# A change to a kernel

A Trainium2 kernel in Tile for eight cores. Each change is traced through the code before it is run; then its result is given, and at the end why.

## The inputs

From the reference program:

~~~python
kernel_name = 'mk_sandwich_d2_jaxref_r8_e1bb50'
~~~

The reference program's inputs, by name, type and shape, before any split over the cores:

~~~text
L0_attn_data: bfloat16 [2, 1024, 128]
L0_attn_W_qkv: bfloat16 [128, 3072]
L0_attn_b_qkv: bfloat16 [3072]
L0_attn_W_out: bfloat16 [1024, 128]
L0_attn_b_out: bfloat16 [128]
L0_ffn_enc_W: bfloat16 [128, 256]
L0_ffn_enc_b: bfloat16 [256]
L0_ffn_s2c_W: bfloat16 [256, 64]
L0_ffn_s2c_b: bfloat16 [64]
L0_ffn_rW1: bfloat16 [64, 64]
L0_ffn_rb1: bfloat16 [64]
L0_ffn_rW2: bfloat16 [64, 8]
L0_ffn_rb2: bfloat16 [8]
L0_ffn_We1: bfloat16 [8, 64, 128]
L0_ffn_be1: bfloat16 [8, 128]
L0_ffn_We2: bfloat16 [8, 128, 64]
L0_ffn_be2: bfloat16 [8, 64]
L0_ffn_c2s_W: bfloat16 [64, 256]
L0_ffn_c2s_b: bfloat16 [256]
L0_ffn_dec_W: bfloat16 [256, 128]
L0_ffn_dec_b: bfloat16 [128]
L0_ffn_ln_g: bfloat16 [128]
L0_ffn_ln_b: bfloat16 [128]
L1_attn_w_qkv: bfloat16 [384, 128]
L1_attn_b_qkv: bfloat16 [384]
L1_attn_w_o: bfloat16 [128, 128]
L1_attn_b_o: bfloat16 [128]
L1_ffn_Wr: bfloat16 [128, 8]
L1_ffn_W1: bfloat16 [8, 128, 512]
L1_ffn_b1: bfloat16 [8, 512]
L1_ffn_W2: bfloat16 [8, 512, 128]
L1_ffn_b2: bfloat16 [8, 128]
~~~

## The kernel

This version passes the check below.

~~~python
import numpy as np
import ml_dtypes
import concourse.bass as bass
import concourse.tile as tile
from concourse import mybir
F32 = mybir.dt.float32
BF = mybir.dt.bfloat16
HF = mybir.dt.float16
I32 = mybir.dt.int32
U32 = mybir.dt.uint32
AF = mybir.ActivationFunctionType
ALU = mybir.AluOpType
AX = mybir.AxisListType
PSUM = bass.MemoryType.PSUM
def input_shard_spec():
    return {"L0_attn_data": ("core_a", None, None)}
SAFE = 60.0
def kernel(tc, ins, outs):
    nc = tc.nc
    out = outs[0]
    x = ins["L0_attn_data"]
    eye = np.eye(128, dtype=np.float32)
    hm = (np.arange(128)[:, None] % 8 == np.arange(128)[None, :] % 8).astype(np.float32)
    c_ident = nc.inline_tensor(eye.astype(np.float16), name="own_ident")
    blk = (np.arange(128)[:, None] // 32 == np.arange(4)[None, :]).astype(np.float32)
    c_misc = nc.inline_tensor(np.concatenate([eye, hm, blk], axis=1).astype(ml_dtypes.bfloat16), name="own_misc")
    with (
        tc.tile_pool(name="wp", bufs=1) as wp,
        tc.tile_pool(name="wk", bufs=2) as wk,
        tc.tile_pool(name="sm", bufs=4) as sm,
    ):
        def row1(ap):
            return ap.rearrange("(a n) -> a n", a=1)
        xk = wp.tile([128, 8, 128], BF, name="xk")
        xs = x[0].rearrange("(p b) d -> p b d", p=128)
        for hh, eng in ((0, nc.sync), (1, nc.scalar)):
            eng.dma_start(out=xk[:, hh * 4:hh * 4 + 4, :], in_=xs[:, hh * 4:hh * 4 + 4, :])
        pid = nc.partition_id()
        grp = pid // 4
        qi = pid % 4
        wqkv = wp.tile([128, 3, 256], BF, name="wqkv")
        nc.sync.dma_start(
            out=wqkv[:],
            in_=ins["L0_attn_W_qkv"][:, :].rearrange("d (s c) -> d s c", s=3)[:, :, bass.ds(qi * 256, 256)],
        )
        ident = wp.tile([128, 128], HF, name="ident")
        nc.sync.dma_start(out=ident[:], in_=c_ident[:, :])
        bq = ins["L0_attn_b_qkv"]
        bcolb = wp.tile([128, 2], BF, name="bcolb")
        nc.sync.dma_start(out=bcolb[:], in_=bq[0:1024].rearrange("(n w) -> w n", w=128)[:, bass.ds(qi * 2, 2)])
        bvb = wp.tile([128, 4, 64], BF, name="bvb")
        nc.sync.dma_start(
            out=bvb[:].rearrange("p h d -> p (h d)"), in_=row1(bq[2048:3072])[:, bass.ds(qi * 256, 256)].to_broadcast([128, 256]),
        )
        dum = wp.tile([1, 4], F32, name="dum")
        ones = wp.tile([1, 256], BF, name="ones")
        nc.gpsimd.memset(ones[:], 1.0)
        wrm = wp.tile([128, 512], HF, name="wrm")
        nc.gpsimd.memset(wrm[:], 0.0)
        vA = wp.tile([128, 8, 4, 65], HF, name="vA")
        nc.gpsimd.memset(vA[:, :, :, 64:65], 1.0)
        nc.scalar.activation(dum[0:1, 0:1], ones[0:1, 0:1], AF.Exp)
        mhalf = wp.tile([128, 4], F32, name="mhalf")
        nc.gpsimd.memset(mhalf[:], -0.5)
        wout = wp.tile([128, 2, 128], BF, name="wout")
        wo_all = ins["L0_attn_W_out"][:, :].rearrange("(j p) d -> p j d", p=128)
        nc.sync.dma_start(out=wout[:], in_=wo_all[:, bass.ds(qi * 2, 2), :])
        misc = wp.tile([128, 260], BF, name="misc")
        nc.sync.dma_start(out=misc[:], in_=c_misc[:, :])
        identb = misc[:, 0:128]
        hmask = misc[:, 128:256]
        blk32 = misc[:, 256:260]
        xo = wp.tile([128, 2, 128], BF, name="xo")
        nc.sync.dma_start(
            out=xo[:],
            in_=x[0].rearrange("(p q b) d -> p q b d", p=128, q=4)[:, bass.ds(qi, 1), :, :],
        )
        rows = wp.tile([1, 2048], BF, name="rows")
        ro = {}
        o = 0
        def addrow(key, ap, n):
            nonlocal o
            ro[key] = (o, n)
            nc.sync.dma_start(out=rows[0:1, o:o + n], in_=ap)
            o += n
        def R(key, i=0, w=None):
            a, n = ro[key]
            w = n if w is None else w
            return rows[0:1, a + i * w:a + i * w + w]
        addrow("b_out", row1(ins["L0_attn_b_out"][:]), 128)
        addrow("enc_b", row1(ins["L0_ffn_enc_b"][:]), 256)
        addrow("s2c_b", row1(ins["L0_ffn_s2c_b"][:]), 64)
        addrow("be2", ins["L0_ffn_be2"][:, :].rearrange("(a e) m -> a (e m)", a=1), 512)
        addrow("c2s_b", row1(ins["L0_ffn_c2s_b"][:]), 256)
        addrow("dec_b", row1(ins["L0_ffn_dec_b"][:]), 128)
        addrow("b1qkv", row1(ins["L1_attn_b_qkv"][:]), 384)
        addrow("b_o", row1(ins["L1_attn_b_o"][:]), 128)
        b2 = wp.tile([128, 128], BF, name="b2")
        g32 = wp.tile([128, 2, 32], HF, name="g32")
        encw = wp.tile([128, 256], BF, name="encw")
        s2cw = wp.tile([128, 2, 64], BF, name="s2cw")
        rw1 = wp.tile([128, 64], BF, name="rw1")
        rw2 = wp.tile([65, 8], BF, name="rw2")
        we1 = wp.tile([128, 8, 128], BF, name="we1")
        we2 = wp.tile([128, 8, 64], BF, name="we2")
        c2sw = wp.tile([128, 256], BF, name="c2sw")
        decw = wp.tile([128, 2, 128], BF, name="decw")
        lng = wp.tile([128, 2, 128], BF, name="lng")
        wqkv1 = wp.tile([128, 3, 128], BF, name="wqkv1")
        wo1 = wp.tile([128, 128], BF, name="wo1")
        wr = wp.tile([128, 8], BF, name="wr")
        w1 = wp.tile([128, 8, 512], HF, name="w1")
        w1a = wp.tile([128, 8, 512], BF, name="w1a")
        w1b = wp.tile([128, 8, 512], BF, name="w1b")
        w2 = wp.tile([128, 8, 4, 128], BF, name="w2")
        send = wp.tile([128, 8, 258], HF, name="send")
        recv = wp.tile([128, 8, 258], HF, name="recv")
        wall = wp.tile([128, 3072], BF, name="wall")
        woall = wp.tile([64, 16, 128], BF, name="woall")
        ball = wp.tile([1, 3072], BF, name="ball")
        def late_loads():
            q = nc.sync
            for t in (rw1, we1):
                nc.gpsimd.memset(t[64:128], 0.0)
            q.dma_start(out=wall[:], in_=ins["L0_attn_W_qkv"][:, :])
            q.dma_start(out=woall[:], in_=ins["L0_attn_W_out"][:, :].rearrange("(h p) d -> p h d", p=64))
            q.dma_start(out=ball[:], in_=row1(bq[:]))
            q.dma_start(out=encw[:], in_=ins["L0_ffn_enc_W"][:, :])
            q.dma_start(out=s2cw[:], in_=ins["L0_ffn_s2c_W"][:, :].rearrange("(j p) d -> p j d", p=128))
            q.dma_start(out=rw1[0:64, :], in_=ins["L0_ffn_rW1"][:, :])
            q.dma_start(out=rw1[64:65, :], in_=row1(ins["L0_ffn_rb1"][:]))
            q.dma_start(out=rw2[0:64, :], in_=ins["L0_ffn_rW2"][:, :])
            q.dma_start(out=rw2[64:65, :], in_=row1(ins["L0_ffn_rb2"][:]))
            q.dma_start(out=we1[0:64, :, :], in_=ins["L0_ffn_We1"][:, :, :].rearrange("e m h -> m e h"))
            q.dma_start(out=we1[64:65, :, :].rearrange("a e h -> a (e h)"), in_=ins["L0_ffn_be1"][:, :].rearrange("(a e) h -> a (e h)", a=1))
            q.dma_start(out=we2[:], in_=ins["L0_ffn_We2"][:, :, :].rearrange("e h m -> h e m"))
            for a in range(2):
                q.dma_start(out=c2sw[a * 64:(a + 1) * 64, :], in_=ins["L0_ffn_c2s_W"][:, :])
            q.dma_start(out=decw[:], in_=ins["L0_ffn_dec_W"][:, :].rearrange("(j p) d -> p j d", p=128))
            for i, k in enumerate(("L0_ffn_ln_g", "L0_ffn_ln_b")):
                q.dma_start(out=lng[:, i, :], in_=row1(ins[k][:]).to_broadcast([128, 128]))
            q.dma_start(out=wqkv1[:], in_=ins["L1_attn_w_qkv"][:, :].rearrange("(j p) d -> p j d", p=128))
            q.dma_start(out=wo1[:], in_=ins["L1_attn_w_o"][:, :])
            q.dma_start(out=wr[:], in_=ins["L1_ffn_Wr"][:, :])
            W1 = ins["L1_ffn_W1"]
            q.dma_start(out=w1a[1:128, :, :], in_=W1[:, 1:128, :].rearrange("e d h -> d e h"))
            q.dma_start(out=w1a[0:1, :, :].rearrange("a e h -> a (e h)"), in_=ins["L1_ffn_b1"][:, :].rearrange("(a e) h -> a (e h)", a=1))
            nc.gpsimd.memset(ct[64:128, :], 0.0)
            nc.gpsimd.memset(ct[64:65, :], 1.0)
            nc.gpsimd.memset(rt[64:65, :], 1.0)
            nc.gpsimd.memset(g32[:], 0.0)
            nc.gpsimd.memset(b2[:], 0.0)
            for k in range(4):
                q.dma_start(out=b2[k * 32:k * 32 + 8, :], in_=ins["L1_ffn_b2"][:, :])
            nc.gpsimd.memset(w1b[0:1, :, :], 0.0)
            q.dma_start(out=w1b[1:128, :, :], in_=W1[:, 0:1, :].rearrange("e a h -> a e h").to_broadcast([127, 8, 512]))
            for e in range(8):
                nc.gpsimd.tensor_tensor(w1[:, e, :], w1a[:, e, :], w1b[:, e, :], ALU.subtract)
            q.dma_start(out=w2[:], in_=ins["L1_ffn_W2"][:, :, :].rearrange("e (n p) d -> p e n d", p=128))
        ct = wp.tile([128, 256], HF, name="ct")
        rt = wp.tile([65, 256], HF, name="rt")
        iota = wp.tile([128, 8], U32, name="iota")
        nc.gpsimd.iota(iota[:], [[1, 8]], base=0, channel_multiplier=0)
        def moments(src, n, tag):
            st = sm.tile([128, n, 6], F32, name="st_" + tag)
            mv = sm.tile([128, n, 2], F32, name="mv_" + tag)
            for b in range(n):
                nc.vector.bn_stats(st[:, b, :], src(b))
            for b in range(n):
                nc.vector.bn_aggr(mv[:, b, :], st[:, b, :])
            return mv
        def rsqrt(var, n, tag):
            rs = sm.tile([128, n], F32, name="rs_" + tag)
            v = sm.tile([128, n], F32, name="v_" + tag)
            nc.vector.tensor_scalar(v[:], var, 1e-5, None, ALU.add)
            nc.gpsimd.tensor_tensor(rs[:], v[:], mhalf[:, 0:n], ALU.pow)
            return rs
        def stats(src, n, tag):
            mv = moments(src, n, tag)
            return mv, rsqrt(mv[:, :, 1], n, tag)
        def norm(dst, src, mv, rs, b):
            nc.vector.tensor_scalar(dst, src, mv[:, b, 0:1], rs[:, b:b + 1], ALU.subtract, ALU.mult)
        ET = mybir.EngineType
        order = tc.manual_schedule(engines={ET.PE, ET.Activation, ET.DVE, ET.Pool})
        order.__enter__()
        pool_y = tc.tile_pool(name="psY", bufs=1, space=PSUM)
        psY = pool_y.__enter__()
        with (
            tc.tile_pool(name="psS", bufs=2, space=PSUM) as psS,
            tc.tile_pool(name="psO", bufs=1, space=PSUM) as psO,
            tc.tile_pool(name="psP", bufs=2, space=PSUM) as psP,
            tc.tile_pool(name="pp", bufs=3) as pp,
        ):
            def keep_warm(n):
                t = psP.tile([128, 512], F32, name="warm0", tag="p")
                for i in range(n):
                    nc.tensor.matmul(t[:], wrm[:, 0:128], wrm[:])
            xnT = wp.tile([128, 1024], HF, name="xnT")
            keep_warm(9)
            st01 = [stats(lambda b: xk[:, g * 4 + b, :], 4, "a%d" % g) for g in range(2)]
            bcol = wp.tile([128, 2], F32, name="bcol")
            nc.gpsimd.tensor_copy(bcol[:], bcolb[:])
            nc.gpsimd.memset(send[:], 0.0)
            qT = wp.tile([128, 4, 2, 256], HF, name="qT")
            kT = wp.tile([128, 2, 1024], HF, name="kT")
            def proj_k(j, g, eng):
                k_ps = psP.tile([128, 512], F32, name="k_ps", tag="p")
                nc.tensor.matmul(k_ps[:], wqkv[:, 1, j * 128:(j + 1) * 128], xnT[:, g * 512:(g + 1) * 512])
                if eng == 0:
                    nc.scalar.copy(kT[:, j, g * 512:(g + 1) * 512], k_ps[:])
                else:
                    nc.vector.tensor_copy(kT[:, j, g * 512:(g + 1) * 512], k_ps[:])
            xns, tps = [], []
            for g in range(2):
                mv, rs = st01[g]
                xn = wp.tile([128, 4, 128], HF, name="xn%d" % g)
                nmr = sm.tile([128, 1], F32, name="nmr%d" % g)
                nc.vector.scalar_tensor_tensor(nmr[:], mv[:, 3, 0:1], -1.0, rs[:, 3:4], ALU.mult, ALU.mult)
                for b in range(3):
                    norm(xn[:, b, :], xk[:, g * 4 + b, :], mv, rs, b)
                nc.scalar.activation(xn[:, 3, :], xk[:, g * 4 + 3, :], AF.Identity, bias=nmr[:], scale=rs[:, 3:4])
                tp = psP.tile([128, 512], HF, name="tp", tag="p")
                for b in (0, 1, 3, 2):
                    if g == 1 and b == 3:
                        proj_k(0, 0, 0)
                    nc.tensor.transpose(tp[:, b * 128:(b + 1) * 128], xn[:, b, :], ident[:])
                if g == 0:
                    keep_warm(4)
                    nc.scalar.copy(xnT[:, 0:512], tp[:])
                else:
                    nc.vector.tensor_copy(xnT[:, 512:1024], tp[:])
            def chunk(c):
                return (qi + (1 + c)) % 4 if c < 3 else qi
            def proj_q(c, j):
                q_ps = psP.tile([128, 256], F32, name="q_ps", tag="p")
                nc.tensor.matmul(q_ps[:], wqkv[:, 0, j * 128:(j + 1) * 128], xnT[:, bass.ds(chunk(c) * 256, 256)])
                nc.vector.tensor_scalar(qT[:, c, j, :], q_ps[:], bcol[:, j:j + 1], None, ALU.add)
            def proj_v(k2):
                ps, tag = ((psY, "yps"), (psO, "ops"), (psP, "p"), (psP, "p"))[k2]
                v_ps = ps.tile([128, 2, 4, 64], F32, name="v_ps", tag=tag)
                for k in range(2):
                    kb = k2 * 2 + k
                    nc.tensor.matmul(v_ps[:, k, :, :], xnT[:, kb * 128:(kb + 1) * 128], wqkv[:, 2, :])
                nc.vector.tensor_tensor(
                    vA[:, k2 * 2:k2 * 2 + 2, :, 0:64], v_ps[:], bvb[:].unsqueeze(1).to_broadcast([128, 2, 4, 64]), ALU.add,
                )
            S, P, O, Y, ON, OT = {}, {}, {}, {}, {}, {}
            def emit_S(g, dummies=0):
                u, cc = divmod(g, 4)
                c, j = divmod(u, 2)
                t = S[g] = psS.tile([128, 2, 2, 256], F32, name="S")
                for i in range(dummies):
                    nc.tensor.matmul(t[:, 0, :, :].rearrange("p k q -> p (k q)"), wrm[:, 0:128], wrm[:])
                for k in range(2):
                    kb = cc * 2 + k
                    for h in range(2):
                        nc.tensor.matmul(
                            t[:, h, k, :],
                            kT[h * 64:(h + 1) * 64, j, kb * 128:(kb + 1) * 128],
                            qT[h * 64:(h + 1) * 64, c, j, :],
                        )
            def emit_exp(g):
                u, cc = divmod(g, 4)
                if cc == 0:
                    P[u] = pp.tile([128, 2, 8, 256], BF, name="P")
                nc.scalar.activation(P[u][:, :, cc * 2:cc * 2 + 2, :], S.pop(g)[:], AF.Exp, scale=0.125)
            def emit_AV(g):
                u, cc = divmod(g, 4)
                c, j = divmod(u, 2)
                if cc == 0:
                    O[u] = psO.tile([128, 4, 65], F32, name="ops", tag="ops")
                for k in range(2):
                    kb = cc * 2 + k
                    for h in range(2):
                        for qb in range(2):
                            nc.tensor.matmul(
                                O[u][:, qb * 2 + h, :],
                                P[u][:, h, kb, qb * 128:(qb + 1) * 128],
                                vA[:, kb, j * 2 + h, :],
                                start=(kb == 0 and h == 0 and qb == 0), stop=(kb == 7), skip_group_check=True,
                            )
            def post1(u):
                ops = O.pop(u)
                ri = sm.tile([128, 4], F32, name="ri")
                nc.vector.reciprocal(ri[:], ops[:, :, 64])
                on = ON[u] = wk.tile([128, 4, 64], HF, name="on")
                nc.vector.tensor_tensor(on[:], ops[:, :, 0:64], ri[:].unsqueeze(2).to_broadcast([128, 4, 64]), ALU.mult)
            def post2(u, ps=None, tag="p"):
                on = ON.pop(u)
                tp = (ps or psP).tile([128, 256], HF, name="otp", tag=tag)
                for qb in range(2):
                    nc.tensor.transpose(tp[:, qb * 128:(qb + 1) * 128], on[:, qb * 2:qb * 2 + 2, :].rearrange("p a b -> p (a b)"), ident[:])
                oT = OT[u] = wk.tile([128, 256], HF, name="oT")
                nc.vector.tensor_copy(oT[:], tp[:])
            def post3(u):
                c, j = divmod(u, 2)
                oT = OT.pop(u)
                if j == 0:
                    Y[c] = psY.tile([128, 2, 128], F32, name="yps", tag="yps")
                for qb in range(2):
                    nc.tensor.matmul(
                        Y[c][:, qb, :], oT[:, qb * 128:(qb + 1) * 128], wout[:, j, :],
                        start=(j == 0 and qb == 0), stop=(j == 1), skip_group_check=True,
                    )
                if j == 1 and c < 3:
                    nc.vector.tensor_copy(
                        send[:, bass.ds(grp * 4 + chunk(c), 1), 0:256].rearrange("p a f -> p (a f)"),
                        Y[c][:].rearrange("p a b -> p (a b)"),
                    )
            mq = wp.tile([128, 4, 2], F32, name="mq")
            mm = wp.tile([128, 4], F32, name="mm")
            def bound_q(c):
                nc.vector.tensor_reduce(mq[:, c, :], qT[:, c, :, :], axis=AX.X, op=ALU.max, apply_absolute_value=True)
            mk = wp.tile([128, 2, 2], F32, name="mk")
            def bound_k(j, i):
                nc.vector.tensor_reduce(
                    mk[:, i, j:j + 1], kT[:, j, i * 512:(i + 1) * 512], axis=AX.X, op=ALU.max, apply_absolute_value=True,
                )
            hsel = wp.tile([128, 2], F32, name="hsel")
            nc.gpsimd.memset(hsel[:], 0.0)
            nc.gpsimd.memset(hsel[0:64, 0:1], 1.0)
            nc.gpsimd.memset(hsel[64:128, 1:2], 1.0)
            onec = wp.tile([128, 1], F32, name="onec")
            nc.gpsimd.memset(onec[:], 1.0)
            msq = wp.tile([128, 2, 4], F32, name="msq")
            def bound1():
                nc.vector.tensor_reduce(mm[:, 0:2], mq[:].rearrange("p c j -> p j c"), axis=AX.X, op=ALU.max)
                nc.vector.tensor_tensor(mm[:, 2:4], mk[:, 0, :], mk[:, 1, :], ALU.max)
                for i in range(2):
                    nc.vector.scalar_tensor_tensor(msq[:, i, :], mm[:], hsel[:, i:i + 1], mm[:], ALU.mult, ALU.mult)
            def bound2():
                nrm = psP.tile([1, 2, 4], F32, name="nrm", tag="p")
                nc.tensor.matmul(nrm[:].rearrange("a i c -> a (i c)"), onec[:], msq[:].rearrange("p i c -> p (i c)"))
                qn = sm.tile([1, 2, 2], F32, name="qn")
                nc.vector.tensor_copy(qn[:], nrm[:, :, 0:2])
                prod = sm.tile([1, 2, 2], F32, name="prod")
                nc.vector.tensor_tensor(prod[:], qn[:], nrm[:, :, 2:4], ALU.mult)
                ok = sm.tile([1, 4], F32, name="okf")
                nc.vector.tensor_scalar(ok[:], prod[:].rearrange("a i c -> a (i c)"), (8.0 * SAFE) ** 2, None, ALU.is_le)
                allok = sm.tile([1, 1], F32, name="allok")
                nc.vector.tensor_reduce(allok[:], ok[:], axis=AX.X, op=ALU.min)
                nc.vector.tensor_scalar(
                    send[0:1, :, 256:257].rearrange("a s f -> a (s f)"), allok[:].to_broadcast([1, 8]), -1.0, 1.0, ALU.mult, ALU.add,
                )
            def add_recv():
                yf = Y[3][:].rearrange("p a b -> p (a b)")
                for b in range(2):
                    nc.tensor.matmul(Y[3][:, b, :], ones[0:1, 0:128], R("b_out"), start=False, stop=False, skip_group_check=True)
                for s in range(4):
                    nc.tensor.matmul(
                        yf, ident[:], recv[:, bass.ds(grp * 4 + s, 1), 0:256].rearrange("p a f -> p (a f)"),
                        start=False, stop=False, skip_group_check=True,
                    )
            def exchange():
                with tc.collective(replica_groups=[list(range(8))], shared_outs=[recv[:]], sems=1) as cc:
                    (rsem,) = cc.sems
                    cc.remote_dma_broadcast_einops(recv[:], send[:], remote_sem=rsem, rearrange="R p S f -> S p R f")
                    cc.wait_inc(rsem, 16, acquire=[recv[:]])
            w1T = wp.tile([128, 3, 128], BF, name="w1T")
            woT = wp.tile([128, 128], BF, name="woT")
            wop = wp.tile([128, 128], BF, name="wop")
            def prep_l1():
                tw = psP.tile([128, 3, 128], BF, name="tw", tag="p")
                for s in range(3):
                    nc.tensor.transpose(tw[:, s, :], wqkv1[:, s, :], identb)
                nc.scalar.copy(w1T[:], tw[:])
                nc.gpsimd.tensor_copy(wop[:].rearrange("d (j h) -> d h j", h=8), wo1[:].rearrange("d (h j) -> d h j", h=8))
                two = psP.tile([128, 128], BF, name="two", tag="p")
                nc.tensor.transpose(two[:], wop[:], identb)
                nc.scalar.copy(woT[:], two[:])
            nmx = wp.tile([128, 2], F32, name="nmx")
            vxe = wp.tile([128, 2], F32, name="vxe")
            xo64 = wp.tile([128, 2, 128], F32, name="xo64")
            def stats_xo():
                mvx = moments(lambda b: xo[:, b, :], 2, "xo")
                nc.vector.tensor_scalar(nmx[:], mvx[:, :, 0], -1.0, None, ALU.mult)
                nc.vector.tensor_scalar(vxe[:], mvx[:, :, 1], 1e-5, None, ALU.add)
                nc.vector.tensor_scalar(xo64[:], xo[:], 1.0 / 64, None, ALU.mult)
            fill = {g: [] for g in range(40)}
            proj_q(0, 0)
            proj_k(0, 1, 0)
            proj_v(0)
            proj_v(1)
            emit_S(0)
            emit_S(1)
            proj_q(0, 1)
            proj_k(1, 0, 1)
            fill[0] += [lambda: proj_k(1, 1, 1), late_loads]
            fill[1] += [lambda: proj_v(2)]
            fill[2] += [lambda: proj_v(3)]
            av = {30: 31}
            for a in range(30):
                av[a] = a // 2 * 2 + 2
            for u in range(7):
                fill[4 * u + 4] += [lambda u=u: post1(u)]
                fill[4 * u + 6] += [lambda u=u: post2(u)]
                fill[4 * u + 8 if u < 6 else 31] += [lambda u=u: post3(u)]
            for c, st in ((1, 4), (2, 12), (3, 20)):
                fill[st] += [lambda c=c: proj_q(c, 0)]
                fill[st + 2] += [lambda c=c: proj_q(c, 1)]
            for st, j, i in ((11, 0, 0), (13, 0, 1), (14, 1, 0), (15, 1, 1)):
                fill[st] += [lambda j=j, i=i: bound_k(j, i)]
            for st, c in ((17, 0), (19, 1), (21, 2), (22, 3)):
                fill[st] += [lambda c=c: bound_q(c)]
            fill[23] += [bound1]
            fill[26] += [bound2]
            fill[27] += [stats_xo]
            fill[28] += [exchange]
            for g in range(32):
                emit_exp(g)
                first = g < 6
                if first:
                    emit_S(g + 2)
                for f in fill[g] if g < 4 else []:
                    f()
                for a in range(31):
                    if av[a] == g:
                        emit_AV(a)
                for f in fill[g] if g >= 4 else []:
                    f()
                if not first and g < 30:
                    emit_S(g + 2)
            emit_AV(31)
            flag = wp.tile([1, 1], I32, name="flag")
            nc.vector.tensor_reduce(flag[:], recv[0:1, :, 256], axis=AX.X, op=ALU.max)
            post1(7)
            prep_l1()
            add_recv()
            yps = Y[3]
        unsafe = nc.values_load(
            flag[0:1, 0:1], min_val=0, max_val=1, skip_runtime_bounds_check_because="the flag is a maximum over zeros and ones",
        )
        with tc.If(unsafe != 0):
            with (
                tc.tile_pool(name="fbS", bufs=1, space=PSUM) as fbS,
                tc.tile_pool(name="fbP", bufs=2, space=PSUM) as fbP,
                tc.tile_pool(name="fbO", bufs=1, space=PSUM) as fbO,
                tc.tile_pool(name="fbs", bufs=2) as fbs,
                tc.tile_pool(name="fb1", bufs=1) as fb1,
            ):
                nc.vector.memset(ON[7][:], 0.0)
                for b in range(2):
                    nc.tensor.matmul(yps[:, b, :], ones[0:1, 0:128], R("b_out"), start=(b == 0), stop=False, skip_group_check=True)
                with tc.For_i(0, 16) as h:
                    qh = fb1.tile([64, 256], F32, name="qh")
                    kh = fb1.tile([64, 1024], F32, name="kh")
                    vh = fb1.tile([128, 8, 64], BF, name="vh")
                    t = fbP.tile([64, 256], F32, name="fq", tag="f")
                    nc.tensor.matmul(t[:], ball[0:1, bass.ds(h * 64, 64)], ones[0:1, :], start=True, stop=False)
                    nc.tensor.matmul(t[:], wall[:, bass.ds(h * 64, 64)], xnT[:, bass.ds(qi * 256, 256)], start=False, stop=True)
                    nc.vector.tensor_copy(qh[:], t[:])
                    for g in range(2):
                        t = fbP.tile([64, 512], F32, name="fk", tag="f")
                        nc.tensor.matmul(t[:], wall[:, bass.ds(h * 64 + 1024, 64)], xnT[:, g * 512:(g + 1) * 512])
                        nc.vector.tensor_copy(kh[:, g * 512:(g + 1) * 512], t[:])
                    t = fbP.tile([128, 8, 64], F32, name="fv", tag="f")
                    for kb in range(8):
                        nc.tensor.matmul(t[:, kb, :], ones[0:1, 0:128], ball[0:1, bass.ds(h * 64 + 2048, 64)], start=True, stop=False)
                        nc.tensor.matmul(t[:, kb, :], xnT[:, kb * 128:(kb + 1) * 128], wall[:, bass.ds(h * 64 + 2048, 64)], start=False, stop=True)
                    nc.vector.tensor_copy(vh[:], t[:])
                    for b in range(2):
                        sc = fbS.tile([128, 1024], F32, name="fsc")
                        for g in range(2):
                            nc.tensor.matmul(sc[:, g * 512:(g + 1) * 512], qh[:, b * 128:(b + 1) * 128], kh[:, g * 512:(g + 1) * 512])
                        mx = fbs.tile([128, 1], F32, name="fmx")
                        nc.vector.tensor_reduce(mx[:], sc[:], axis=AX.X, op=ALU.max)
                        nm = fbs.tile([128, 1], F32, name="fnm")
                        nc.vector.tensor_scalar(nm[:], mx[:], -0.125, None, ALU.mult)
                        pr = fbs.tile([128, 1024], HF, name="fpr")
                        ssum = fbs.tile([128, 1], F32, name="fsum")
                        nc.scalar.activation(pr[:], sc[:], AF.Exp, bias=nm[:], scale=0.125, accum_out=ssum[:])
                        ri = fbs.tile([128, 1], F32, name="fri")
                        nc.vector.reciprocal(ri[:], ssum[:])
                        pt = fbs.tile([128, 8, 128], HF, name="fpt")
                        for g in range(2):
                            t = fbP.tile([128, 4, 128], HF, name="ftp", tag="f")
                            for kb in range(4):
                                nc.tensor.transpose(t[:, kb, :], pr[:, (g * 4 + kb) * 128:(g * 4 + kb + 1) * 128], ident[:])
                            nc.vector.tensor_copy(pt[:, g * 4:g * 4 + 4, :], t[:])
                        o = fbO.tile([128, 64], F32, name="fo")
                        for kb in range(8):
                            nc.tensor.matmul(o[:], pt[:, kb, :], vh[:, kb, :], start=(kb == 0), stop=(kb == 7))
                        on = fbs.tile([128, 64], HF, name="fon")
                        nc.vector.tensor_scalar(on[:], o[:], ri[:], None, ALU.mult)
                        t = fbP.tile([64, 128], HF, name="fot", tag="f")
                        nc.tensor.transpose(t[:], on[:], ident[:])
                        ot = fbs.tile([64, 128], HF, name="fotS")
                        nc.vector.tensor_copy(ot[:], t[:])
                        nc.tensor.matmul(
                            yps[:, b, :], ot[:], woall[:, bass.ds(h, 1), :].rearrange("p a d -> p (a d)"),
                            start=False, stop=False, skip_group_check=True,
                        )
        if True:
            nc.scalar.activation(dum[0:1, 1:2], ones[0:1, 0:1], AF.Sigmoid)
            n4 = wp.tile([128, 2, 128], HF, name="n4")
            nc.gpsimd.memset(n4[:, :, 0:1], 1.0)
            def warm(t, n, src=None):
                src = wrm if src is None else src
                for i in range(n):
                    nc.tensor.matmul(t, src[:, 0:t.shape[0]], src[:, 0:t.shape[1]])
            def mid(y, base, tag, n=None, during=None):
                X, nm, ve, X64 = base
                mv = moments(lambda b: y[:, b, :], 2, tag)
                def col(name):
                    return sm.tile([128, 2], F32, name=name + "_" + tag)
                v, rs, rv, nmu, cov, vv, ve2, rs2, nm2 = [col(k) for k in ("v", "rs", "rv", "nmu", "cov", "vv", "ve", "rs2", "nm2")]
                nc.vector.tensor_scalar(v[:], mv[:, :, 1], 1e-5, None, ALU.add)
                nc.gpsimd.tensor_tensor(rs[:], v[:], mhalf[:, 0:2], ALU.pow)
                nc.vector.tensor_scalar(nmu[:], mv[:, :, 0], -1.0, None, ALU.mult)
                nc.vector.reciprocal(rv[:], v[:])
                junk = wk.tile([128, 2, 128], BF, name="junk")
                def covar(b):
                    nc.vector.scalar_tensor_tensor(
                        junk[:, b, :], y[:, b, :], mv[:, b, 0:1], X64[:, b, :], ALU.subtract, ALU.mult, accum_out=cov[:, b:b + 1],
                    )
                covar(0)
                nc.vector.tensor_tensor(vv[:], mv[:, :, 1], rv[:], ALU.mult)
                covar(1)
                if during is not None:
                    during(junk[:].rearrange("p b d -> p (b d)"))
                nc.vector.tensor_tensor(vv[:], vv[:], ve[:], ALU.add)
                for b in range(2):
                    nc.vector.scalar_tensor_tensor(ve2[:, b:b + 1], cov[:, b:b + 1], rs[:, b:b + 1], vv[:, b:b + 1], ALU.mult, ALU.add)
                nc.gpsimd.tensor_tensor(rs2[:], ve2[:], mhalf[:, 0:2], ALU.pow)
                for b in range(2):
                    nc.vector.scalar_tensor_tensor(nm2[:, b:b + 1], nmu[:, b:b + 1], rs[:, b:b + 1], nm[:, b:b + 1], ALU.mult, ALU.add)
                xx = wp.tile([128, 2, 128], F32, name="x_" + tag)
                for b in range(2):
                    nc.vector.scalar_tensor_tensor(xx[:, b, :], y[:, b, :], rs[:, b:b + 1], X[:, b, :], ALU.mult, ALU.add)
                last = n is not None
                lo = 1 if last else 0
                if last:
                    x64 = wk.tile([128, 2, 128], F32, name="xc")
                    for b in range(2):
                        nc.scalar.activation(x64[:, b, :], xx[:, b, :], AF.Identity, bias=nm2[:, b:b + 1])
                if n is None:
                    n = wk.tile([128, 2, 128], HF, name="n_" + tag)
                for b in range(2):
                    nc.vector.tensor_scalar(n[:, b, lo:], xx[:, b, lo:], nm2[:, b:b + 1], rs2[:, b:b + 1], ALU.add, ALU.mult)
                if not last:
                    x64 = wk.tile([128, 2, 128], F32, name="x64_" + tag)
                    nc.scalar.activation(x64[:], xx[:], AF.Copy, scale=1.0 / 64)
                return (xx, nm2, ve2, x64), n, rs2
        def transposed(ps, n, tag, fill=None):
            tp = ps.tile([128, 256], HF, name="tp_" + tag, tag="a")
            nT = wk.tile([128, 256], HF, name="nT_" + tag)
            for b in range(2):
                nc.tensor.transpose(tp[:, b * 128:(b + 1) * 128], n[:, b, :], ident[:])
            nc.vector.tensor_copy(nT[:], tp[:])
            if fill is not None:
                warm(fill, 3)
            return nT
        def gates(lg, dt, tag, sigmoid, between=lambda: None):
            mx = sm.tile([128, 2, 8], F32, name="mx_" + tag)
            ix = sm.tile([128, 2, 8], U32, name="ix_" + tag)
            for b in range(2):
                nc.vector.max(mx[:, b, :], lg[:, b, :])
            d = sm.tile([128, 2], F32, name="d_" + tag)
            nc.vector.scalar_tensor_tensor(d[:], mx[:, :, 0], -1.0, mx[:, :, 1], ALU.mult, ALU.subtract)
            for b in range(2):
                nc.vector.max_index(ix[:, b, :], mx[:, b, :], lg[:, b, :])
            if not sigmoid:
                nc.vector.tensor_scalar(d[:], d[:], 0.5, None, ALU.mult)
            t = sm.tile([128, 2, 8], F32, name="t_" + tag)
            between()
            for b in range(2):
                nc.scalar.activation(
                    t[:, b, :], lg[:, b, :], AF.Sigmoid if sigmoid else AF.Tanh, bias=d[:, b:b + 1], scale=2.0 if sigmoid else 1.0,
                )
            e = sm.tile([128, 2, 2, 8], F32, name="e_" + tag)
            nc.vector.tensor_tensor(
                e[:], iota[:].unsqueeze(1).unsqueeze(1).to_broadcast([128, 2, 2, 8]),
                ix[:, :, 0:2].unsqueeze(3).to_broadcast([128, 2, 2, 8]), ALU.is_equal,
            )
            m = sm.tile([128, 2, 8], F32, name="m_" + tag)
            nc.vector.tensor_tensor(m[:], e[:, :, 0, :], e[:, :, 1, :], ALU.add)
            g = sm.tile([128, 2, 8], dt, name="g_" + tag)
            if sigmoid:
                nc.vector.tensor_tensor(g[:], t[:], m[:], ALU.mult)
            else:
                nc.vector.tensor_scalar(m[:], m[:], 0.5, None, ALU.mult)
                nc.vector.scalar_tensor_tensor(g[:], t[:], 1.0, m[:], ALU.add, ALU.mult)
            return g
        on1 = ones[0:1, 0:128]
        with (
            tc.tile_pool(name="psA", bufs=2, space=PSUM) as psA,
            tc.tile_pool(name="psB", bufs=2, space=PSUM) as psB,
            tc.tile_pool(name="psH", bufs=2, space=PSUM) as psH,
            tc.tile_pool(name="psW2", bufs=1, space=PSUM) as psW,
        ):
            wt = psW.tile([128, 256], F32, name="warm_c")
            post2(7, psA, "a")
            warm(wt[:], 4)
            post3(7)
            warm(wt[:], 7)
            enc = [psB.tile([128, 256], F32, name="enc%d" % i, tag="b") for i in range(2)]
            for i in range(2):
                nc.tensor.matmul(enc[i][:], R("enc_b", i, 128), ones[0:1, :], start=True, stop=False)
            sp = [wk.tile([128, 256], HF, name="sp%d" % i) for i in range(2)]
            eos = []
            for hf in range(2):
                eo = psH.tile([128, 2, 4, 64], F32, name="eo", tag="h")
                for b in range(2):
                    nc.tensor.matmul(eo[:, b, :, :], on1, R("be2", hf, 256), start=(b == 0), stop=False, skip_group_check=True)
                eos.append(eo)
            ct_ps = psA.tile([64, 256], F32, name="ct_ps", tag="a")
            nc.tensor.matmul(ct_ps[:], R("s2c_b"), ones[0:1, :], start=True, stop=False)
            b1, n2, _ = mid(yps, (xo, nmx, vxe, xo64), "a", during=lambda t: warm(wt[:], 9, t))
            n2T = transposed(psA, n2, "c", wt[:])
            for i in range(2):
                nc.tensor.matmul(enc[i][:], encw[:, i * 128:(i + 1) * 128], n2T[:], start=False, stop=True)
                nc.scalar.activation(sp[i][:], enc[i][:], AF.Sigmoid)
            warm(wt[:], 3)
            for i in range(2):
                nc.tensor.matmul(ct_ps[:], s2cw[:, i, :], sp[i][:], start=False, stop=(i == 1))
            nc.vector.tensor_copy(ct[0:64, :], ct_ps[:])
            r_ps = psA.tile([64, 256], F32, name="r_ps", tag="a")
            warm(wt[:], 5)
            nc.tensor.matmul(r_ps[:], rw1[:], ct[:])
            nc.scalar.activation(rt[0:64, :], r_ps[:], AF.Tanh)
            hT = wk.tile([128, 8, 256], HF, name="hT")
            hp = []
            def emit_h0(e2):
                ps, tag = (psY, "yps") if e2 == 2 else (psB, "b")
                h_ps = ps.tile([128, 2, 256], F32, name="h_ps", tag=tag)
                for e in range(2):
                    nc.tensor.matmul(h_ps[:, e, :], we1[:, e2 * 2 + e, :], ct[:])
                hp.append(h_ps)
            def relu(e2):
                if e2 == 0:
                    nc.vector.tensor_scalar(hT[:, 0:2, :], hp[0][:], 0.0, None, ALU.max)
                else:
                    nc.scalar.activation(hT[:, e2 * 2:e2 * 2 + 2, :], hp[e2][:], AF.Relu)
            emit_h0(0)
            relu(0)
            emit_h0(1)
            relu(1)
            lg = psA.tile([128, 2, 8], F32, name="lg", tag="a")
            for b in range(2):
                nc.tensor.matmul(lg[:, b, :], rt[:, b * 128:(b + 1) * 128], rw2[:])
            emit_h0(2)
            emit_h0(3)
            g = gates(lg, HF, "m0", True, lambda: relu(2))
            relu(3)
            of_ps = psA.tile([128, 256], F32, name="of_ps", tag="a")
            eg = wk.tile([128, 2, 8, 64], HF, name="eg")
            for hf in range(2):
                if hf == 1:
                    smp = [ps.tile([128, 256], F32, name="sm%d" % i, tag=tag) for i, (ps, tag) in enumerate(((psB, "b"), (psY, "yps")))]
                    for i in range(2):
                        nc.tensor.matmul(smp[i][:], R("c2s_b", i, 128), ones[0:1, :], start=True, stop=False)
                    warm(wt[:], 2)
                for b in range(2):
                    for e in range(4):
                        nc.tensor.matmul(
                            eos[hf][:, b, e, :], hT[:, hf * 4 + e, b * 128:(b + 1) * 128], we2[:, hf * 4 + e, :],
                            start=False, stop=True, skip_group_check=True,
                        )
                for b in range(2):
                    nc.vector.tensor_tensor(
                        eg[:, b, hf * 4:hf * 4 + 4, :], eos[hf][:, b, :, :],
                        g[:, b, hf * 4:hf * 4 + 4].unsqueeze(2).to_broadcast([128, 4, 64]), ALU.mult,
                    )
            warm(wt[:], 4)
            for hf in range(2):
                for b in range(2):
                    for e in range(hf * 4, hf * 4 + 4, 2):
                        nc.tensor.matmul(
                            of_ps[:, b * 128:(b + 1) * 128], eg[:, b, e:e + 2, :].rearrange("p a m -> p (a m)"), ident[:],
                            start=(hf == 0 and b == 0 and e == 0), stop=(e == 6), skip_group_check=True,
                        )
            of = wk.tile([128, 256], HF, name="of")
            nc.vector.tensor_copy(of[:], of_ps[:])
            sp2 = [wk.tile([128, 256], HF, name="sp2%d" % i) for i in range(2)]
            de_ps = psA.tile([128, 2, 128], F32, name="de_ps", tag="a")
            for b in range(2):
                nc.tensor.matmul(de_ps[:, b, :], on1, R("dec_b"), start=(b == 0), stop=False, skip_group_check=True)
            warm(wt[:], 2)
            for i in range(2):
                nc.tensor.matmul(smp[i][:], c2sw[:, i * 128:(i + 1) * 128], of[:], start=False, stop=True)
                nc.scalar.activation(sp2[i][:], smp[i][:], AF.Sigmoid)
            warm(wt[:], 2)
            for i in range(2):
                for b in range(2):
                    nc.tensor.matmul(de_ps[:, b, :], sp2[i][:, b * 128:(b + 1) * 128], decw[:, i, :], start=False, stop=(i == 1), skip_group_check=True)
            kvp = [psB.tile([128, 256], F32, name="kv%d" % b, tag="b") for b in range(2)]
            for b in range(2):
                nc.tensor.matmul(kvp[b][:], on1, R("b1qkv")[:, 128:384], start=True, stop=False)
            q_ps = psH.tile([128, 256], F32, name="q1_ps", tag="h")
            nc.tensor.matmul(q_ps[:], R("b1qkv")[:, 0:128], ones[0:1, :], start=True, stop=False)
            y1_ps = psH.tile([128, 2, 128], F32, name="y1_ps", tag="h")
            for b in range(2):
                nc.tensor.matmul(y1_ps[:, b, :], on1, R("b_o"), start=(b == 0), stop=False, skip_group_check=True)
            warm(wt[:], 24)
            de = wk.tile([128, 2, 128], F32, name="de")
            nc.scalar.activation(de[:], de_ps[:], AF.Sigmoid)
            nc.scalar.activation(dum[0:1, 2:3], de[0:1, 0, 0:1], AF.Gelu)
            mv, rs = stats(lambda b: de[:, b, :], 2, "d")
            w = wk.tile([128, 2, 128], F32, name="w")
            z = wk.tile([128, 2, 128], F32, name="z")
            for b in range(2):
                nc.vector.scalar_tensor_tensor(w[:, b, :], de[:, b, :], mv[:, b, 0:1], lng[:, 0, :], ALU.subtract, ALU.mult)
            for b in range(2):
                nc.vector.scalar_tensor_tensor(z[:, b, :], w[:, b, :], rs[:, b:b + 1], lng[:, 1, :], ALU.mult, ALU.add)
            b2x, n3, _ = mid(z, b1, "b", during=lambda t: warm(wt[:], 13, t))
            n3T = transposed(psA, n3, "f", wt[:])
            kv = [wk.tile([128, 256], HF, name="kvs%d" % b) for b in range(2)]
            for b in range(2):
                nc.tensor.matmul(kvp[b][:], n3T[:, b * 128:(b + 1) * 128], w1T[:, 1:3, :].rearrange("p a b -> p (a b)"), start=False, stop=True)
            nc.scalar.copy(kv[0][:], kvp[0][:])
            nc.vector.tensor_copy(kv[1][:], kvp[1][:])
            nc.tensor.matmul(q_ps[:], w1T[:, 0, :], n3T[:], start=False, stop=True)
            q1 = wk.tile([128, 256], HF, name="q1")
            KV_ps = psA.tile([128, 128], F32, name="KV_ps", tag="a")
            for b in range(2):
                nc.tensor.matmul(KV_ps[:], kv[b][:, 128:256], kv[b][:, 0:128], start=(b == 0), stop=(b == 1))
            KVf = wk.tile([128, 128], HF, name="KVf")
            nc.vector.scalar_tensor_tensor(KVf[:], KV_ps[:], 1.0 / 64, hmask, ALU.mult, ALU.mult)
            nc.scalar.activation(q1[:], q_ps[:], AF.Copy, scale=64.0)
            G_ps = psA.tile([128, 128], F32, name="G_ps", tag="a")
            warm(wt[:], 3)
            nc.tensor.matmul(G_ps[:], KVf[:], woT[:])
            warm(wt[:], 12)
            G = wk.tile([128, 128], HF, name="G")
            nc.vector.tensor_copy(G[:], G_ps[:])
            Ga = wp.tile([128, 8, 128], HF, name="Ga")
            with tc.collective(replica_groups=[list(range(8))], shared_outs=[Ga[:]], sems=1) as cc:
                (gsem,) = cc.sems
                cc.remote_dma_broadcast_einops(Ga[:], G[:], remote_sem=gsem, repeat="R p f -> S p R f")
                cc.wait_inc(gsem, 16, acquire=[Ga[:]])
            for b in range(2):
                for s in range(4):
                    nc.tensor.matmul(
                        y1_ps[:, b, :], q1[:, b * 128:(b + 1) * 128],
                        Ga[:, bass.ds(grp * 4 + s, 1), :].rearrange("p a f -> p (a f)"),
                        start=False, stop=(s == 3), skip_group_check=True,
                    )
            warm(wt[:], 26)
            b3, _, n4rs = mid(y1_ps, b2x, "g", n4)
        pool_y.__exit__(None, None, None)
        with (
            tc.tile_pool(name="psG", bufs=3, space=PSUM) as psG,
            tc.tile_pool(name="gp", bufs=4) as gp,
            tc.tile_pool(name="psE", bufs=2, space=PSUM) as psE,
        ):
            n4l = wk.tile([128, 2, 128], HF, name="n4l")
            n4c = b3[3]
            def low(b):
                nc.vector.scalar_tensor_tensor(n4l[:, b, :], n4c[:, b, :], n4rs[:, b:b + 1], n4[:, b, :], ALU.mult, ALU.subtract)
            low(0)
            n4T = transposed(psE, n4, "h")
            low(1)
            acc = wp.tile([128, 2, 128], F32, name="acc")
            def emit_h(e):
                h = psG.tile([128, 4, 256], F32, name="h1", tag="g")
                for n in range(4):
                    nc.tensor.matmul(h[:, n, :], w1[:, e, n * 128:(n + 1) * 128], n4T[:])
                return h
            def emit_gelu(h):
                ge = gp.tile([128, 4, 256], HF, name="ge")
                nc.scalar.activation(ge[:], h[:], AF.Gelu)
                return ge
            def emit_y(e, ge):
                ye = psE.tile([128, 4 if e == 3 else 2, 128], F32, name="ye", tag="a")
                for b in range(2):
                    for n in range(4):
                        nc.tensor.matmul(ye[:, b, :], ge[:, n, b * 128:(b + 1) * 128], w2[:, e, n, :], start=(n == 0), stop=(n == 3))
                if e == 3:
                    for b in range(2):
                        nc.tensor.matmul(ye[:, 2 + b, :], gD[:, b, :, :].rearrange("p k r -> p (k r)"), b2[:])
                for b in range(2):
                    if e == 0:
                        nc.vector.tensor_scalar(acc[:, b, :], ye[:, b, :], g1[:, b, e:e + 1], None, ALU.mult)
                    else:
                        nc.vector.scalar_tensor_tensor(acc[:, b, :], ye[:, b, :], g1[:, b, e:e + 1], acc[:, b, :], ALU.mult, ALU.add)
                if e == 3:
                    nc.vector.tensor_tensor(acc[:], ye[:, 2:4, :], acc[:], ALU.add)
            ges = {}
            ges[0] = emit_gelu(emit_h(0))
            tpl = psE.tile([128, 256], HF, name="tp_l", tag="a")
            n4lT = wk.tile([128, 256], HF, name="nT_l")
            for b in range(2):
                nc.tensor.transpose(tpl[:, b * 128:(b + 1) * 128], n4l[:, b, :], ident[:])
            nc.vector.tensor_copy(n4lT[:], tpl[:])
            h1 = emit_h(1)
            lg1 = psE.tile([128, 2, 8], F32, name="lg1", tag="a")
            for b in range(2):
                for a, nT in enumerate((n4T, n4lT)):
                    nc.tensor.matmul(lg1[:, b, :], nT[:, b * 128:(b + 1) * 128], wr[:], start=(a == 0), stop=(a == 1))
            ges[1] = emit_gelu(h1)
            g1 = gates(lg1, F32, "m1", False)
            ges[2] = emit_gelu(emit_h(2))
            gT = wk.tile([128, 2, 32], HF, name="gT")
            gD = wk.tile([128, 2, 4, 32], HF, name="gD")
            xf = wk.tile([128, 2, 128], F32, name="xf")
            for e in range(8):
                emit_y(e, ges.pop(e))
                if e < 5:
                    ges[e + 3] = emit_gelu(emit_h(e + 3))
                if e == 1:
                    nc.vector.tensor_copy(g32[:, :, 0:8], g1[:])
                    nc.vector.transpose(gT[:].rearrange("p b c -> p (b c)"), g32[:].rearrange("p b c -> p (b c)"))
                    nc.vector.tensor_tensor(
                        gD[:], gT[:].unsqueeze(2).to_broadcast([128, 2, 4, 32]),
                        blk32.unsqueeze(1).unsqueeze(3).to_broadcast([128, 2, 4, 32]), ALU.mult,
                    )
                    sh = sm.tile([128, 2], F32, name="sh")
                    nc.vector.tensor_tensor(sh[:], b3[1][:], nmx[:], ALU.subtract)
                    for b in range(2):
                        nc.vector.tensor_scalar(xf[:, b, :], b3[0][:, b, :], sh[:, b:b + 1], None, ALU.add)
            mv, rs = stats(lambda b: acc[:, b, :], 2, "i")
            ac = wk.tile([128, 2, 128], F32, name="ac")
            for b in range(2):
                nc.vector.tensor_scalar(ac[:, b, :], acc[:, b, :], mv[:, b, 0:1], None, ALU.subtract)
            x4 = wp.tile([128, 2, 128], BF, name="x4")
            for b in range(2):
                nc.vector.scalar_tensor_tensor(x4[:, b, :], ac[:, b, :], rs[:, b:b + 1], xf[:, b, :], ALU.mult, ALU.add)
            xa = wp.tile([128, 8, 256], BF, name="xa")
            xf4 = x4[:].rearrange("p b d -> p (b d)")
            quarters = [slice(i * 32, i * 32 + 32) for i in range(4)]
            ov = out.rearrange("n (p b) d -> p n (b d)", p=128)
            with tc.collective(replica_groups=[list(range(8))], shared_outs=[xa[:]], sems=4) as cc:
                for h, sem in zip(quarters, cc.sems):
                    cc.remote_dma_broadcast_einops(xa[h], xf4[h], remote_sem=sem, repeat="R p f -> S p R f")
                for i, (h, sem) in enumerate(zip(quarters, cc.sems)):
                    cc.wait_inc(sem, 16, acquire=[xa[h]])
                    (nc.sync, nc.scalar)[i % 2].dma_start(
                        out=ov[h], in_=xa[h].rearrange("p (n r) f -> p n (r f)", n=2),
                    )
        order.__exit__(None, None, None)
~~~

## The check

Each version is built for the chip and then run in the instruction-level simulator with its race detector on. The run must end, and the outputs must be finite and agree with the reference within bounds. A version can fail by a data race, a semaphore race, a deadlock, NaN or inf, wrong values, a read of memory that it has not written, or a refusal by the build. The simulator fills memory that was never written with NaN and refuses most reads of bytes that still belong to an earlier tile. Tile gives a tile its slot at its first write; tiles of one tag take their slots in the order in which the code first writes them, while other ready work may be reordered; a deadlock over slots is found when the kernel is built. The race detector takes semaphore waits and drains, with what follows from them, as order. Queue order serves between TensorE's matmuls and transposes, except in the row-tile case below; on another engine it does not order a compute instruction's write after an earlier compute instruction's read, whatever the distance. It also counts as data races, when nothing orders them, two engines on one PSUM bank and 32-partition quadrant, reads included; two matmuls from different row tiles of one tiling mode into one bank and quadrant; and two Pool instructions in which different Q7 cores both read or both write the same 16 partitions, the cores being counted from each operand's start partition. A wait on an engine's compute instruction covers its earlier compute instructions. Most reads of SBUF or PSUM bytes last written under another tensor's name are refused, padding included.

## Change 1, to the kernel above

~~~diff
--- before.py
+++ after.py
@@ -395,14 +395,13 @@
                 fill[4 * u + 4] += [lambda u=u: post1(u)]
                 fill[4 * u + 6] += [lambda u=u: post2(u)]
                 fill[4 * u + 8 if u < 6 else 31] += [lambda u=u: post3(u)]
-            for c, st in ((1, 4), (2, 12), (3, 20)):
-                fill[st] += [lambda c=c: proj_q(c, 0)]
-                fill[st + 2] += [lambda c=c: proj_q(c, 1)]
+            for c, j, st in ((1, 0, 3), (1, 1, 7), (2, 0, 11), (2, 1, 15), (3, 0, 19), (3, 1, 23)):
+                fill[st] += [lambda c=c, j=j: proj_q(c, j)]
             for st, j, i in ((11, 0, 0), (13, 0, 1), (14, 1, 0), (15, 1, 1)):
                 fill[st] += [lambda j=j, i=i: bound_k(j, i)]
             for st, c in ((17, 0), (19, 1), (21, 2), (22, 3)):
                 fill[st] += [lambda c=c: bound_q(c)]
-            fill[23] += [bound1]
+            fill[25] += [bound1]
             fill[26] += [bound2]
             fill[27] += [stats_xo]
             fill[28] += [exchange]
~~~

### Trace

1. Hunk one replaces the loop that queues `proj_q`. Old stages: (1,0) at 4, (1,1) at 6, (2,0) at 12, (2,1) at 14, (3,0) at 20, (3,1) at 22. New stages: 3, 7, 11, 15, 19, 23. It touches the `fill` lists, PSUM tag "p" of `psP` (2 slots), `qT[:, c, j, :]`, and the runtime index `chunk(c)`. Hunk two moves `bound1` from `fill[23]` to `fill[25]`, touching `mq`, `mk`, `mm`, `msq`. No semaphore or shape changes.

2. Does each score matmul still follow the projection it reads? `emit_S(g + 2)` has `u, cc = divmod(g, 4)` and `c, j = divmod(u, 2)`. Unit 2 (c=1, j=0) starts with S(8), emitted at loop 6; its projection is at 3. Unit 3 starts with S(12) at loop 10; projection at 7. Unit 4: S(16) at loop 14, projection at 11. Unit 5: S(20) at loop 18, projection at 15. Unit 6: S(24) at loop 22, projection at 19. Unit 7: S(28) at loop 26, projection at 23. All six projections come at least three stages early, so the attention scores are sound.

3. Are the operands ready for the earliest one, `proj_q(1, 0)` at stage 3? It reads `xnT[:, bass.ds(chunk(c) * 256, 256)]`, of which both halves are written in the `for g in range(2)` block before the main loop, and `wqkv` and `bcol`, also earlier. `for f in fill[g] if g < 4 else []` runs it after `emit_S(5)`, which does not need it. It closes there.

4. Does tag "p" jam? Every `q_ps` is read by the `tensor_scalar` right after its matmul, so each slot's release precedes its next claim in written order. At stage 7 no other "p" tile is queued; at 11, `bound_k` uses no PSUM; at 15, 19 and 23 the neighbours are reductions only. At 26 `post2(5)` and `nrm` use the tag in succession, as their readers follow at once. No cycle arises, with the order fixed by `tc.manual_schedule`.

5. Now the other reader of `qT`. `bound_q(c)` does `nc.vector.tensor_reduce(mq[:, c, :], qT[:, c, :, :], ...)`, which covers both j=0 and j=1. Its stages are `((17, 0), (19, 1), (21, 2), (22, 3))`, unaltered. For c=0 both halves are written before the loop. For c=1, stages 3 and 7 precede 19. For c=2, stages 11 and 15 precede 21.

6. For c=3, j=0 is written at 19, but j=1 only at 23, while `bound_q(3)` runs at 22. Formerly both sat in `fill[22]`, the projection appended first. The stage-22 list now holds `post2(4)` and `bound_q(3)`, with no projection.

7. Might something else have written `qT[:, 3, 1, :]`, or might scheduling move the reduce? The only writer of `qT` is `proj_q`, one (c, j) block of 256 columns per call, with no memset. `ET.DVE` is in the manually scheduled engines, and both instructions are on VectorE, so the written order is the execution order. In Tile's tracking the later write is merely a write after this read. So 256 fp16 elements per partition are read unwritten, on every schedule.

8. Is it a stale tile rather than blank memory? `qT` lives in `wp` with bufs=1, opened first and held throughout; nothing printed shows an earlier owner. The bytes are therefore never-written NaN.

9. Where would it go? `mq[:, 3, 1]` would feed `bound1` at 25, then `msq`, the matmul into `nrm`, and `is_le`. The illegal read stands regardless.

10. `bound1` at 25 still precedes `bound2` at 26, and `send[0:1, :, 256:257]` is still filled before `exchange` at 28. `mk` is complete by stage 15. Moving `bound1` past 23 does not delay `bound_q(3)`, so it does not help.

11. Ranking: the one certain fault is the reduce over `qT[:, 3, 1, :]` one stage before its producer. It is met before any value reaches an output. A report of it as NaN on the way is the nearest alternative; the primary event is a read of memory not yet written. Forecast: the version will fail with that read.

Verdict before the run: it reads memory that it has not written, or goes out of bounds (chance of passing: 4 in 100).

### Result

The version read memory that it had not written, or went out of bounds.

~~~text
concourse.bass_interp.WorkerFailure: Worker process crashed during simulation: 1 (exit code 1), 2 (exit code 1), 3 (exit code 1), 4 (exit code 1), 5 (exit code 1), 6 (exit code 1), 7 (exit code 1), 8 (exit code 1)
Worker 1 raised RuntimeError: Attempt to read data for sbuf tensor qT_232 (id: 56) accessed memory that's partially uninitialized
(The other workers' errors are in this exception's `raised`, and on stderr.)
~~~

## Trying a fix

Step 6 found this fault: the message's `qT_232 (id: 56)`, reported by Worker 1, is the tile `qT`, and "partially uninitialized" fits `qT[:, 3, 1, :]`. `bound_q(3)` must follow stage 23 and precede `bound1` at 25, so stage 24 keeps the change's spacing.

~~~diff
--- before.py
+++ after.py
@@ -400,5 +400,5 @@
             for st, j, i in ((11, 0, 0), (13, 0, 1), (14, 1, 0), (15, 1, 1)):
                 fill[st] += [lambda j=j, i=i: bound_k(j, i)]
-            for st, c in ((17, 0), (19, 1), (21, 2), (22, 3)):
+            for st, c in ((17, 0), (19, 1), (21, 2), (24, 3)):
                 fill[st] += [lambda c=c: bound_q(c)]
             fill[25] += [bound1]
~~~

`proj_q(3, 1)` writes the last block at 23, the reduce reads both blocks at 24, and `bound1` reads `mq` at 25. The other three reduces already follow both their projections. The moved reduce claims no PSUM slot and shares stage 24 with `post3(4)` and `post1(5)`, the latter on the same VectorE order. A second fault hidden by the first, over tag "p", seems unlikely, since each tile there is read right after its matmuls. Chance of passing: 95 in 100.

The patched version passed the check.

The pass confirms that the write-before-read order suffices. The patched version was not run on a chip. The patch cures the fault and gives up no part of the change. "must follow stage 23" is too strong: `(23, 3)` would also serve, as `fill[23]` gets `proj_q(3, 1)` first. "each tile there is read right after its matmuls" is false: the tag "p" tile of `keep_warm` has no reader.

## Why change 1 failed

The rule that decides the case comes from the message and the check: a VectorE read that covers unwritten bytes of an SBUF tensor is refused. In the original kernel `fill[22]` held both calls, and the loop over `proj_q` appended first, so the write preceded the read.

By the code a chip would be harmed as well: the maximum would be taken over leftover bytes, and the safety flag could then miss an unsafe exponent, or call the fallback needlessly. Not run.

The trace in hindsight. The forecast was right. Steps 5 and 6 decided it, by setting the unaltered stage 22 of `bound_q(3)` against the new stage 23 of its second half.

A small slip, in step 4: "at 15, 19 and 23 the neighbours are reductions only". Stage 23 has no neighbour, since `bound1` left for 25 and `fill[23]` holds `proj_q(3, 1)` alone; the slot conclusion stands, and the pass of the patched version, which keeps all six projection stages, bears it out. Step 1 also speaks of two hunks, where the diff prints one hunk with two edits.

Step 9's path of a NaN through the compare was a guess, and the refusal came before it. Steps 4 and 7 took the order from `tc.manual_schedule`, whose body is not printed. The results settle that the read came before the bytes were written, not how the flag would have come out.

To carry over. When producers that fill parts of one buffer are spread over new pipeline stages, list every reader with the parts it covers, not just the main consumer, and compare its stage with that of the last part it covers; within one stage, compare the order of appending.
